# A change to a kernel

A Trainium2 kernel in raw Bass. Each change is traced through the code before it is run; then its result is given, and at the end why.

## The inputs

From the reference program:

~~~python
kernel_name = 'mk_macaron_d2_jaxref_r4_e44e8f'
~~~

The reference program's inputs, by name, type and shape:

~~~text
L0_attn_x: float32 [2, 2048, 256]
L0_attn_Wq: float32 [256, 256]
L0_attn_Wk: float32 [256, 256]
L0_attn_Wv: float32 [256, 256]
L0_attn_Wff: float32 [256, 256]
L0_attn_bff: float32 [256]
L0_ffn_gate_w: float32 [6, 256]
L0_ffn_gate_b: float32 [6]
L0_ffn_ew1: float32 [6, 256, 256]
L0_ffn_ew2: float32 [6, 256, 256]
L0_ffn_ew3: float32 [6, 256, 256]
L0_ffn_fc1: float32 [256, 256]
L0_ffn_fc2: float32 [256, 256]
L0_ffn_fc3: float32 [256, 256]
L1_attn_w_q: float32 [256, 256]
L1_attn_w_k: float32 [256, 256]
L1_attn_w_v: float32 [256, 256]
L1_attn_w_o: float32 [256, 256]
L1_attn_rel_emb: float32 [65, 16]
L1_ffn_wf: float32 [256, 256]
L1_ffn_uf: float32 [256, 256]
L1_ffn_bf: float32 [256]
L1_ffn_wi: float32 [256, 256]
L1_ffn_ui: float32 [256, 256]
L1_ffn_bi: float32 [256]
L1_ffn_wc: float32 [256, 256]
L1_ffn_uc: float32 [256, 256]
L1_ffn_bc: float32 [256]
L1_ffn_wo: float32 [256, 256]
L1_ffn_uo: float32 [256, 256]
L1_ffn_bo: float32 [256]
L1_ffn_in_c: float32 [256]
~~~

## The kernel

This version passes the check below. Parts that the changes do not touch are left out, as marked.

~~~python
from contextlib import ExitStack
import numpy as np
import concourse.bass as bass
from concourse import mybir
ALU = mybir.AluOpType
ACT = mybir.ActivationFunctionType
F32 = mybir.dt.float32
BF16 = mybir.dt.bfloat16
F32R = mybir.dt.float32r
AX_X = mybir.AxisListType.X
P = 128
D = 256
C = D // P
NB, S = 2, 2048
TOK = NB * S
TT = TOK // P
BLK = 512
TB = BLK // P
# ... lines 19 to 21 left out
H, DH = 16, 16
HC = P // DH
# ... lines 24 to 26 left out
        self.nc, self.io = nc, io
# ... lines 28 to 35 left out
        first = [n for n in nums if n - 1 not in nums]
        after = [n + 1 for n in nums if n + 1 not in nums]
# ... lines 38 to 47 left out
    def sb(name, shape, dt=F32):
        return ctx.enter_context(nc.sbuf_tensor(name, shape, dt))
    k.X = sb("X", [P, TT, D])
    k.xn = sb("xn", [P, 2, TB, D])
# ... lines 52 to 55 left out
    k.psum = ctx.enter_context(nc.psum_tensor("psum", [P, 8, BLK], F32))
# ... lines 57 to 59 left out
    def sb(name, shape):
        return ctx.enter_context(k.nc.sbuf_tensor(f"{name}{n}", shape, F32))
# ... lines 62 to 70 left out
        self.xn = sem("ln_xn")
# ... lines 72 to 113 left out
        for half in range(2):
            body(it * 2 + half, half, False)
    for half in range(2):
# ... lines 117 to 121 left out
        for half in range(2):
            body(it * 2 + half, half, False)
    for half in range(2):
# ... lines 125 to 127 left out
        for half in range(2):
            body(it * 2 + half, half, 2)
    for half in range(2):
        body(blocks - 2 + half, half, 1 - half)
def load_stage(k, ctx):
    nc, io = k.nc, k.io
# ... lines 134 to 146 left out
def moe_stage(k, ctx, run):
    nc, io = k.nc, k.io
    sem = lambda name: k.semaphore(f"moe{run}_{name}")
    with ExitStack() as local:
        def sb(name, shape, dt=F32):
            return local.enter_context(nc.sbuf_tensor(f"moe{run}_{name}", shape, dt))
        NW = 3 * C * D
# ... lines 154 to 176 left out
        s_w = sem("weights")
# ... lines 178 to 196 left out
        with nc.Block() as block:
            @block.sync
            def _(sp):
                sp.wait_ge(s_zero, 1)
                sp.dma_start(gwT[:, :, :], io["gwT"][:, :, :]).then_inc(s_w, 16)
                sp.dma_start(gb[:, :], io["gb"][:, :]).then_inc(s_w, 16)
                sp.dma_start(tie[:, :], io["tie"][:, :]).then_inc(s_w, 16)
                for e in range(E + 1):
# ... lines 205 to 212 stand in the diff
                ln.pool_rstd(pool, 0, 0)
                def blockwise(n, half, last):
# ... lines 215 to 223 left out
            def _(pe):
                def transpose(n, half, c):
                    if c == 0:
                        pe.wait_ge(ln.xn, n + 1)
# ... lines 228 to 331 left out
            def _(dve):
# ... lines 333 to 394 left out
                def split(e):
                    dve.wait_ge(w_hi, e + 1)
                    part = slice(e * NW, (e + 1) * NW)
# ... lines 398 to 400 left out
                dve.wait_ge(s_w, 16 * 3)
# ... lines 402 to 423 left out
NH = NB * H
KT = S // P
QB = S // BLK
REL = 32
BAND = REL + P
SKEW = BAND + 1
NEG = -1e18
GROUP = 4
VW = DH + 1
VP = 32
def batch(n):
    return n // (NBLK // NB)
def within(n):
    return n % (NBLK // NB)
# ... lines 438 to 444 stand in the diff
    k.RD = dram(k, "reciprocals", (NH, S))
# ... lines 446 to 461 stand in the diff
    with ExitStack() as local:
        def sb(name, shape, dt=F32):
            return local.enter_context(nc.sbuf_tensor(f"qkvc_{name}", shape, dt))
        NW = 3 * C * D
        HW = H // 2 * REL
# ... lines 467 to 471 left out
        cs = sb("rope", [P, 2, S])
# ... lines 473 to 476 left out
        hmask = sb("hmask", [P, HC])
# ... lines 478 to 482 left out
        s_w = sem("weights")
# ... lines 484 to 496 left out
        W_DMAS = 5
        with nc.Block() as block:
            @block.sync
            def _(sp):
                sp.dma_start(w_in[:, :], io["attn1_w"][:, 0:NW]).then_inc(s_w, 16)
                sp.dma_start(cs[:, :, :], io["rope"][:, :, :]).then_inc(s_w, 16)
                sp.dma_start(hmask[:, :], io["hmask"][:, :]).then_inc(s_w, 16)
                sp.dma_start(relt[:, :, :], io["relT"][:, :, :]).then_inc(s_w, 16)
                row = io["rel"][0:1, :].unsqueeze(1).to_broadcast([P, H, DH])
                sp.dma_start(rel0row[:, :, :], row).then_inc(s_w, 16)
                def store(n, u):
                    kind, e = u // 2, u % 2
                    sp.wait_ge(lo_ready, n * NU + u + 1)
                    dst = k.QC[kind][:, e, bass.ds(batch(n) * H, H), :, bass.ds(within(n) * BLK, BLK)]
                    sp.dma_start(dst.rearrange("t h p c -> (h p) t c"), parts[:, u, :, :].bitcast(F32)).then_inc(s_parts[u], 16)
                def store_rel(n, half):
                    sp.wait_ge(b_free, 2 + n * 2 + 2)
                    dst = k.TD[bass.ds(batch(n) * H, H), :, bass.ds(within(n) * TB, TB), :].rearrange("h p t j -> p h (t j)")
# ... lines 515 to 707 left out
PARTS_ROWS = 3 * DH
TILE_ROWS = 64
FULL_BANKS = 3
WIDE = 2 * BLK
# ... lines 712 to 715 left out
def qkv_full_stage(k, ctx, V):
    nc, io = k.nc, k.io
    sem = lambda name: k.semaphore(f"qkvf_{name}")
    with ExitStack() as local:
        def sb(name, shape, dt=F32):
            return local.enter_context(nc.sbuf_tensor(f"qkvf_{name}", shape, dt))
        NW = 3 * C * D
# ... lines 723 to 729 left out
        s_w = sem("weights")
# ... lines 731 to 743 left out
                def store(n, u):
                    kind, m = u // C, u % C
                    sp.wait_ge(lo_ready, CREDIT + n * NU + u + 1)
                    dst = k.QF[kind][:, bass.ds(batch(n) * D + m * P, P), bass.ds(within(n) * BLK, BLK)]
                    sp.dma_start(dst.rearrange("t p c -> p t c"), parts[:, u, :, :].bitcast(F32)).then_inc(s_parts[u], 16)
# ... lines 749 to 871 left out
def heads_full_stage(k, ctx, V):
    nc, io = k.nc, k.io
    sem = lambda name: k.semaphore(f"full_{name}")
    with ExitStack() as local:
        def sb(name, shape, dt=F32):
            return local.enter_context(nc.sbuf_tensor(f"full_{name}", shape, dt))
# ... lines 878 to 881 left out
        osb = sb("out", [P, 2, BLK])
        mx = sb("tops", [P, 2, KT, 2])
        mm = sb("top", [P, 2, KT])
        rows = sb("rows", [KT, 2, P], F32R)
# ... lines 886 to 899 left out
        pv_done = sem("pv_done")
# ... lines 901 to 906 left out
        o_free = sem("o_free")
        o_stored = [sem(f"o_stored{r}") for r in range(2)]
# ... lines 909 to 912 left out
        def far_of(p):
            return p if p < ROW_AT else p - 1
        def segment(q, left):
            out = [(1, (q + 1) % 4, p) for p in range(AHEAD, SEG)] if left else []
            if left > 1:
                out += [(2, (q + 2) % 4, p) for p in range(AHEAD) if p != ROW_AT]
            return out
        ROW_KT = (SEG - AHEAD + ROW_AT) // 2 - 1
        with nc.Block() as block:
            @block.sync
            def _(sp):
                def load(i, q):
                    sp.wait_ge(pv_done, i * KT + KT)
                    row = bass.ds(i * DH, DH)
                    for base in (0, TILE_ROWS):
                        sp.dma_start(q_sb[base:base + 2 * DH, q, :].bitcast(F32), k.QF[0][0:2, row, :]).then_inc(qk_loaded[q], 16)
                        sp.dma_start(q_sb[base + 2 * DH:base + 3 * DH, q, :].bitcast(F32), k.QF[0][0, row, :]).then_inc(qk_loaded[q], 16)
                        sp.dma_start(k_sb[base:base + DH, q, :].bitcast(F32), k.QF[1][0, row, :]).then_inc(qk_loaded[q], 16)
                        sp.dma_start(k_sb[base + DH:base + 3 * DH, q, :].bitcast(F32), k.QF[1][0:2, row, :]).then_inc(qk_loaded[q], 16)
                def row_load(i, q):
                    sp.wait_ge(row_done, 1 + i + 1)
                    for base in (0, TILE_ROWS):
                        at = base + PARTS_ROWS
                        dst = q_sb[at:at + 1, q, :].bitcast(F32)
                        sp.dma_start(dst, rows[:, q % 2, :].bitcast(F32)).then_inc(row_loaded[q], 16)
                def store(j, r):
                    sp.wait_ge(o_free, 1 + j + 1)
                    for b in range(QB):
                        cols = slice(b * BLK, (b + 1) * BLK)
                        sp.dma_start(k.ND[bass.ds(j * DH, DH), cols], osb[32 * b:32 * b + DH, r, :]).then_inc(o_stored[r], 16)
                        sp.dma_start(k.DD[bass.ds(j, 1), cols], osb[32 * b + DH:32 * b + VW, r, :]).then_inc(o_stored[r], 16)
# ... lines 944 to 952 left out
                def body(i, q):
                    load(i + 3, (q + 3) % 4)
                    store(i - 1, (q + 1) % 2)
                    row_load(i + 1, (q + 1) % 4)
# ... lines 957 to 971 left out
                def body(i, q, left):
                    pool.wait_ge(pv_done, PVC + (i - 1) * KT)
                    src = V[:, bass.ds(i // H, 1), bass.ds(i % H, 1), :, :].rearrange("p a b t d -> p (a b t) d")
                    nc.gpsimd.tensor_copy(vh[:, q % 2, :, 0:DH], src).then_inc(vh_ready, 1)
# ... lines 976 to 1057 left out
                def exps(i, q, kt, units):
                    if units[0] == 0:
                        act.wait_ge(pv_done, PVC + i * KT + kt - 3)
                    for n in units:
                        u = kt * NQ + n
                        act.wait_ge(s_ready, i * NS + u + 1)
                        nc.scalar.activation(pT[:, kt % 4, n * BLK:(n + 1) * BLK], k.psum[:, bank(q, u), :],
                                             ACT.Exp).then_inc(p_ready, 1)
# ... lines 1066 to 1068 left out
                def out(i, r):
                    act.wait_ge(pv_done, PVC + (i + 1) * KT)
                    act.wait_ge(o_stored[r], 16 * (1 + 2 * QB * (i // 2)))
                    nc.scalar.copy(osb[:, r, :], k.psum[:, 7, :]).then_inc(o_free, 1)
                row(0, 0)
                exps(0, 0, 0, (0, 1, 2))
                def body(i, q, left):
                    exps(i, q, 0, (3,))
                    for kt in range(1, KT):
                        exps(i, q, kt, range(NQ))
                        if left and kt == ROW_KT + 1:
                            act.wait_ge(row_loaded[(q + 3) % 4], 32 * ((i + 3) // 4 + (q + 3) % 4 // 3))
                            row(i + 1, (q + 1) % 4)
                    if left:
                        exps(i + 1, (q + 1) % 4, 0, (0, 1, 2))
                    out(i, q % 2)
                full_heads_loop(act, body)
            @block.vector
            def _(dve):
# ... lines 1088 to 1113 left out
                def body(i, q, left):
                    for ahead, h, p in segment(q, left):
                        if p == 1 and ahead == 2:
                            top(i + 1, (q + 1) % 4)
                        far(i + ahead, h, p)
                    if left == 1:
                        top(i + 1, (q + 1) % 4)
                full_heads_loop(dve, body)
NSTEP = KT // 2
# ... lines 1123 to 1131 left out
def step_maxima(n):
    small, large = n, KT - 1 - n
    far = lambda t: max(t * P - REL, 0)
    first = min(far(large), WIDE)
# ... lines 1136 to 1138 left out
    at, second = 0, []
    for t, lo, hi, entry in rest:
        second.append((t, lo, hi, at, entry))
        at = BLK if hi - lo <= BLK else hi - lo
# ... lines 1143 to 1151 left out
def heads_causal_stage(k, ctx, V):
    nc, io = k.nc, k.io
    sem = lambda name: k.semaphore(f"causal_{name}")
    with ExitStack() as local:
        def sb(name, shape, dt=F32):
            return local.enter_context(nc.sbuf_tensor(f"causal_{name}", shape, dt))
        q_sb = sb("q", [P, 4, S], F32R)
        k_sb = sb("k", [P, 4, S], F32R)
# ... lines 1160 to 1174 stand in the diff
        SEG = NF + 1
        LOADS = 8
        PVC = 4 * NSTEP
        PC = NS
        UNITS = [step_units(n) for n in range(NSTEP)]
        MAXIMA = [u for n in range(NSTEP) for u in step_maxima(n)]
# ... lines 1181 to 1186 stand in the diff
        const = sem("const")
        s_ready = sem("s_ready")
        p_ready = sem("p_ready")
        pv_done = sem("pv_done")
# ... lines 1191 to 1193 left out
        mm_ready = sem("mm_ready")
        row_ready = sem("row_ready")
# ... lines 1196 to 1202 stand in the diff
            return 4 + (q + u) % FULL_BANKS
        def slot(q, p):
            return 2 * ((q * SEG + p) % 2)
        def far_of(p):
            return p if p < ROW_AT else p - 1
# ... lines 1208 to 1218 stand in the diff
                out += [(2, (q + 2) % 4, p) for p in range(LEAD) if p != ROW_AT]
            return out
        SIDE = (0, 1, 1, 0, 1)
        ROW_STEP = (SEG - LEAD + ROW_AT + 2) // 3 - 1
# ... lines 1223 to 1247 stand in the diff
                        at = base + PARTS_ROWS
                        dst = q_sb[at:at + 1, q, :].bitcast(F32)
# ... lines 1250 to 1292 stand in the diff
                for q in (2, 3):
                    nc.gpsimd.memset(k_sb[:, q, :].bitcast(F32), 1.0).then_inc(ones, 1)
                pool.wait_ge(const, 1)
                def gather(i, q):
                    pool.wait_ge(pv_done, PVC + (i - 1) * NSTEP)
                    src = V[:, bass.ds(i // H, 1), bass.ds(i % H, 1), :, :].rearrange("p a b t d -> p (a b t) d")
                    nc.gpsimd.tensor_copy(vh[:, q % 2, :, 0:DH], src).then_inc(vh_ready, 1)
                def store_band(i, n):
                    pool.wait_ge(m_free, 2 + i * NF + 3 * n + 3)
                    dst = k.PB[bass.DynSlice(i * KT + n, 2, KT - 1 - 2 * n), 0:P * BAND].rearrange("t (r c) -> r t c", c=BAND)
                    pool.dma_start(dst, band_pair(n)).then_inc(band_stored[n], 16)
                gather(0, 0)
                for p in range(SEG):
                    if p != ROW_AT and far_of(p) % 3 == 2:
                        store_band(0, far_of(p) // 3)
                for p in range(LEAD):
                    if p != ROW_AT and far_of(p) % 3 == 2:
                        store_band(1, far_of(p) // 3)
# ... lines 1311 to 1319 stand in the diff
            @block.tensor
            def _(pe):
                def score(i, q, n, x):
# ... lines 1323 to 1333 left out
                    at = slice(base, base + PARTS_ROWS + 1)
# ... lines 1335 to 1339 left out
                def bias(q, n, x):
                    kt, lo, hi = UNITS[n][x]
                    b = bank(q, n * NU + x)
                    for t, diagonal in unit_bias(UNITS[n][x]):
                        at = (t - lo) * P
# ... lines 1345 to 1352 left out
                def weighted(i, q, n):
                    pe.wait_ge(p_ready, PC + i * NS + (n + 1) * NU)
                    if n == 0:
                        pe.wait_ge(vh_ready, i + 1)
                        pe.wait_ge(o_free, i + 1)
                    for kt in (n, KT - 1 - n):
                        for j in range(QB):
                            tiles = range(kt + (j - kt) % QB, KT, QB)
                            if not tiles:
                                continue
                            first = place(n, tiles[0], kt)
# ... lines 1364 to 1366 left out
                    last.then_inc(pv_done, 1)
# ... lines 1368 to 1414 left out
                def body(i, q, left):
                    ring = segment(q, left)
                    for n in range(NSTEP):
# ... lines 1418 to 1421 left out
                        more = n + 1 < NSTEP or left
# ... lines 1423 to 1440 left out
            def _(act):
                act.sem_inc(p_ready, PC)
                act.sem_inc(o_free, 1)
                act.sem_inc(row_done, 1)
                def exps(i, q, n, units):
                    if units[0] == 0:
                        act.wait_ge(pv_done, PVC + i * NSTEP + n - 1)
                    for x in units:
                        u = n * NU + x
                        kt, lo, hi = UNITS[n][x]
                        first = place(n, lo, kt)
                        act.wait_ge(s_ready, i * NS + u + 1)
                        dst = pT[:, n % 2, first:first + hi - lo, :].rearrange("p t c -> p (t c)")
                        nc.scalar.activation(dst, k.psum[:, bank(q, u), 0:(hi - lo) * P], ACT.Exp).then_inc(p_ready, 1)
# ... lines 1455 to 1477 stand in the diff
                dve.sem_inc(pv_done, PVC)
                dve.sem_inc(m_free, 2)
                for q in (0, 1):
# ... lines 1481 to 1489 stand in the diff
                    kind, pieces = MAXIMA[u]
                    dve.wait_ge(m_ready, i * NF + u + 1)
# ... lines 1492 to 1494 left out
                            last = nc.vector.reduce_max(mx[:, r, t, entry:entry + 1], both[:, off:off + hi - lo], AX_X)
                    else:
# ... lines 1497 to 1505 stand in the diff
                                                                  bt[:, q, t, c0:BAND], 1.0, -3e38, ALU.add, ALU.max,
                                                                  mx[:, r, t, 2:3])
                    last.then_inc(m_free, 1)
                def tops(i, q, first=False):
# ... lines 1510 to 1513 left out
                    if not first:
# ... lines 1515 to 1534 stand in the diff
def alloc_big(k, ctx):
    n = k.scratch = k.scratch + 1
    k.big = ctx.enter_context(k.nc.sbuf_tensor(f"big{n}", [P, 19 * 1024], F32))
def full_attention(k, ctx):
    alloc_full_attention(k, ctx)
    with ExitStack() as local:
        V = local.enter_context(k.nc.sbuf_tensor("full_values", [P, NB, H, KT, DH], F32))
# ... lines 1542 to 1548 left out
def project_full_stage(k, ctx):
    nc, io = k.nc, k.io
    sem = lambda name: k.semaphore(f"proj0_{name}")
    big = k.big
    at = [0]
    def take(n):
        at[0] += n
        return big[:, at[0] - n:at[0]]
    w = take(C * D).rearrange("p (c f) -> p c f", c=C)
    num = take(2 * C * BLK).rearrange("p (r c n) -> p r c n", r=2, c=C)
    rd = take(2 * C * BLK).rearrange("p (r c n) -> p r c n", r=2, c=C)
# ... lines 1560 to 1580 stand in the diff
            sp.dma_start(k.RD.rearrange("i (b c) -> (i b) c", b=QB), rec).then_inc(s_rec, 16)
            sp.wait_ge(s_rec, 32)
            def load(n, half):
                sp.wait_ge(o_ready, (n + 1) * C)
                cols = bass.ds(within(n) * BLK, BLK)
# ... lines 1586 to 1592 stand in the diff
        @block.tensor
        def _(pe):
# ... lines 1595 to 1605 stand in the diff
                    for t2 in range(2):
                        t = 2 * pair + t2
                        for c in range(C):
                            last_mm = nc.tensor.matmul(k.psum[:, 4 + pair, t2 * D:(t2 + 1) * D],
# ... lines 1610 to 1614 left out
        def _(dve):
            dve.sem_inc(o_ready, 2 * C)
            dve.sem_inc(y_free, 2)
            dve.wait_ge(s_rec, 16)
# ... lines 1619 to 1630 stand in the diff
                                            ALU.add).then_inc(s_b, 1)
                    dve.wait_ge(s_b, n * 2 + pair + 1)
                    dve.wait_ge(y_ready, 4 + n * 2 + pair + 1)
                    nc.vector.tensor_tensor(tiles, k.psum[:, 4 + pair, :].rearrange("p (t n) -> p t n", t=2), tiles,
                                            ALU.add).then_inc(y_free, 1)
            looped(dve, NBLK, blockwise)
def project_causal_stage(k, ctx):
    nc, io = k.nc, k.io
    sem = lambda name: k.semaphore(f"proj1_{name}")
    with ExitStack() as local:
        def sb(name, shape, dt=F32):
            return local.enter_context(nc.sbuf_tensor(f"proj1_{name}", shape, dt))
        w = sb("w", [P, C, D])
        num = sb("num", [P, 2, C, BLK])
        rd = sb("recip", [P, 2, C, BLK])
        o = sb("o", [P, 2, C, BLK])
        sm = sb("sum", [P, C, BLK])
        rec = sb("rec", [P, BLK])
# ... lines 1649 to 1653 left out
        jmask = sb("jmask", [P, GROUP])
        dbig = sb("dbig", [P, GROUP, DH])
        s_w, s_rec, s_rc = sem("weights"), sem("recip_dma"), sem("recip")
        s_top = sem("tops")
        s_ld = [sem(f"loaded{r}") for r in range(2)]
# ... lines 1659 to 1664 left out
        o_ready = sem("o_ready")
        y_ready, y_free = sem("y_ready"), sem("y_free")
        W_DMAS = 3 + GROUP
# ... lines 1668 to 1674 stand in the diff
                def band(n, half):
                    sp.wait_ge(tp_ready, (n + 1) * TB)
                    for t in range(TB):
                        tile = bass.DynSlice(batch(n) * H * KT + within(n) * TB + t, H, KT)
                        src = k.PB[tile, 1:1 + P * SKEW].rearrange("h (r c) -> r h c", c=SKEW)[:, :, 0:REL]
                        sp.dma_start(wt[:, half, t, :].rearrange("p (h j) -> p h j", h=H), src).then_inc(s_wt[half], 16)
# ... lines 1681 to 1689 stand in the diff
                wv = io["attn1_w"].rearrange("p (k x) -> p k x", x=C * D)
                sp.dma_start(w[:, :, :].rearrange("p c f -> p (c f)"), wv[:, 3, :]).then_inc(s_w, 16)
                for g in range(GROUP):
                    sp.dma_start(rel[g * REL:(g + 1) * REL, :], io["rel"][1:1 + REL, :]).then_inc(s_w, 16)
                sp.dma_start(rel0[:, :], io["rel"][0:1, :].to_broadcast([P, DH])).then_inc(s_w, 16)
                sp.dma_start(jmask[:, :], io["jmask"][:, :]).then_inc(s_w, 16)
                sp.wait_ge(s_rc, 1)
                sp.dma_start(k.RD.rearrange("i (b c) -> (i b) c", b=QB), rec[:, :]).then_inc(s_rec, 16)
                sp.wait_ge(s_rec, 32)
# ... lines 1699 to 1706 left out
            def _(pe):
                pe.sem_inc(tp_ready, 2 * TB)
                pe.wait_ge(s_w, 16 * W_DMAS)
# ... lines 1710 to 1726 left out
                def out(n, half):
                    pe.wait_ge(o_ready, 2 * C + (n + 1) * C)
                    for pair in range(2):
                        pe.wait_ge(y_free, n * 2 + pair + 1)
                        for t2 in range(2):
                            t = 2 * pair + t2
                            for c in range(C):
                                last = nc.tensor.matmul(k.psum[:, 4 + pair, t2 * D:(t2 + 1) * D],
                                                        o[:, half, c, t * P:(t + 1) * P], w[:, c, :],
                                                        start=(c == 0), stop=(c == C - 1))
                        last.then_inc(y_ready, 1)
# ... lines 1738 to 1749 left out
            def _(act):
# ... lines 1751 to 1754 left out
                def copy(n, t):
                    act.wait_ge(tp_ready, 2 * TB + n * TB + t + 1)
                    if t == 0:
                        act.wait_ge(ex_ready, 2 * C + (n - 1) * C)
                    nc.scalar.copy(wT[:, :, t * P:(t + 1) * P],
                                   k.psum[:, 6 + t % 2, :].rearrange("p (g n) -> p g n", n=P)).then_inc(tp_free, 1)
# ... lines 1761 to 1774 left out
            def _(dve):
                dve.sem_inc(o_ready, 2 * C)
                dve.sem_inc(y_free, 2)
                def lower(n, half):
                    dve.wait_ge(s_wt[half], 16 * TB * (n // 2 + 1))
                    for t in range(TB):
                        scores = wt[:, half, t, :].rearrange("p (h j) -> p h j", h=H)
# ... lines 1782 to 1788 stand in the diff
                    dve.wait_ge(y_ready, n * 2 + 2)
                    for c in range(C):
                        dve.wait_ge(sum_done, C + n * C + c + 1)
                        nc.vector.tensor_tensor(o[:, half, c, :], sm[:, c, :], rd[:, half, c, :], ALU.mult).then_inc(o_ready, 1)
                def update(n):
                    for pair in range(2):
                        tiles = k.X[:, bass.ds(n * TB + 2 * pair, 2), :]
                        dve.wait_ge(y_ready, 4 + n * 2 + pair + 1)
                        nc.vector.tensor_tensor(tiles, k.psum[:, 4 + pair, :].rearrange("p (t n) -> p t n", t=2), tiles,
# ... lines 1798 to 1801 left out
                dve.wait_ge(s_rec, 16)
                nc.vector.reciprocal(rec[:, :], rec[:, :]).then_inc(s_rc, 1)
                dve.wait_ge(s_w, 16 * W_DMAS)
                nc.vector.tensor_tensor(rel[:, :], rel[:, :], rel0[:, :], ALU.subtract).then_inc(s_rel, 1)
                dve.wait_ge(s_rel, 1)
                nc.vector.tensor_tensor(dbig[:, :, :], rel[:, :].unsqueeze(1).to_broadcast([P, GROUP, DH]),
                                        jmask[:, :].unsqueeze(2).to_broadcast([P, GROUP, DH]), ALU.mult).then_inc(s_rel, 1)
# ... lines 1809 to 1817 left out
def lstm_stage(k, ctx, run):
    nc, io = k.nc, k.io
    sem = lambda name: k.semaphore(f"lstm{run}_{name}")
    big = k.big
    at = [0]
    def take(n):
        at[0] += n
        return big[:, at[0] - n:at[0]]
# ... lines 1826 to 1841 left out
    s_w, s_b0 = sem("weights"), sem("b0")
# ... lines 1843 to 1847 left out
    o_ready = sem("o_ready")
# ... lines 1849 to 1851 left out
    with nc.Block() as block:
# ... lines 1853 to 1953 left out
        def _(dve):
# ... lines 1955 to 1987 left out
            def blockwise(n, r, last):
# ... lines 1989 to 1993 left out
                for i in range(NO):
                    dve.wait_ge(o_ready, n * NO + i + 1)
                    nc.vector.tensor_tensor(pre[:, i % 2, :].rearrange("p (t n) -> p t n", t=2),
                                            k.psum[:, 6 + i % 2, :].rearrange("p (t n) -> p t n", t=2),
                                            bo.unsqueeze(1).to_broadcast([P, 2, D]), ALU.add).then_inc(pre_done, 1)
# ... lines 1999 to 2003 left out
    nc, io = k.nc, k.io
# ... lines 2005 to 2025 left out
def causal_attention(k, ctx):
    with ExitStack() as local:
        V = local.enter_context(k.nc.sbuf_tensor("causal_values", [P, NB, H, KT, DH], F32))
# ... lines 2029 to 2033 left out
def lstm(run):
    def stage(k, ctx):
        with ExitStack() as local:
            alloc_scratch(k, local)
            lstm_stage(k, ctx, run)
    return stage
STAGES = [moe(0), full_attention, moe(1), lstm(0), causal_attention, lstm(1)]
def _tables():
    f = np.float32
    inv = (f(1.0) / f(10000.0) ** (np.arange(0, DH, 2, dtype=f) / f(DH))).astype(f)
    ang = np.outer(np.arange(S, dtype=f), inv).astype(f)
    cos, sin = np.cos(ang).astype(f), np.sin(ang).astype(f)
# ... lines 2046 to 2056 stand in the diff
    return np.ascontiguousarray(w.reshape(n, C, P, o).transpose(2, 0, 1, 3).reshape(P, n * C * o))
def kernel(**inputs):
# ... lines 2059 to 2086 left out
    maps, io = {}, {}
# ... lines 2088 to 2090 left out
        io[name] = nc.dram_tensor(f"in_{name}", v.shape, _mybir.dt.from_np(v.dtype), kind="ExternalInput").ap()
# ... lines 2092 to 2095 left out
~~~

## The check

Each version is built for the chip and then run in the instruction-level simulator with its race detector on. The run must end, and the outputs must be finite and agree with the reference within bounds. A version can fail by a data race, a semaphore race, a deadlock, NaN or inf, wrong values, a read of memory that it has not written, or a refusal by the build. The simulator fills memory that was never written with NaN and refuses most reads of bytes that still belong to an earlier tile.

## Change 1, to the kernel above

~~~diff
--- before.py
+++ after.py
@@ -205,8 +205,6 @@
                     if e >= 2:
                         sp.wait_ge(w_lo, e - 1)
                     sp.dma_start(w_in[:, e % 2, :], io["moe_w"][:, e * NW:(e + 1) * NW]).then_inc(s_in[e % 2], 16)
-                if run == 1:
-                    fill_bias_tiles(k, sp)
             @block.gpsimd
             def _(pool):
                 nc.gpsimd.memset(pT[:, :, :], 0.0).then_inc(s_zero, 1)
@@ -438,7 +436,8 @@
 def dram(k, name, shape, dt=F32):
     return k.nc.dram_tensor(name, shape, dt, kind="Internal").ap()
 HALF = DH // 2
-FILLS = 4
+BIAS_ROW = KT * BAND + 1
+PAIRS = 4
 def alloc_attention(k, ctx):
     k.ND = dram(k, "out_heads", (NH * DH, S))
     k.DD = dram(k, "denominators", (NH, S))
@@ -446,16 +445,9 @@
     k.QC = [dram(k, f"rot_parts{m}", (2, 2, NH, HALF, S)) for m in range(2)]
     k.MD = dram(k, "row_tops", (NH, P, KT))
     k.TD = dram(k, "rel_scores", (NH, P, KT, REL))
-    k.BB = dram(k, "bias_tiles", (NH * KT * P * SKEW + SKEW,))
+    k.BB = dram(k, "bias_tiles", (NH * P * BIAS_ROW + 1,))
+    k.OD = dram(k, "causal_heads", (NH, VW, S))
     k.PB = dram(k, "band_scores", (NH * KT, P * SKEW + 4))
-    k.filled = k.nc.alloc_semaphore(name="bias_filled")
-def fill_bias_tiles(k, sp):
-    n = NH // FILLS
-    for i in range(FILLS):
-        tiles = k.BB[0:NH * KT * P * SKEW].rearrange("(t x) -> t x", x=P * SKEW)
-        dst = tiles[i * n * KT:(i + 1) * n * KT, 0:P * BAND]
-        src = k.io["bias0"][0:1, :].to_broadcast([n * KT, P * BAND])
-        sp.dma_start(dst, src).then_inc(k.filled, 16)
 def qkv_causal_stage(k, ctx, V):
     nc, io = k.nc, k.io
     sem = lambda name: k.semaphore(f"qkvc_{name}")
@@ -1160,15 +1152,19 @@
         bt = sb("bias", [P, 4, KT, BAND])
         pT = sb("probs", [P, 2, KT + 1, P])
         vh = sb("vh", [P, 2, KT, VP])
-        osb = sb("out", [P, 2, BLK])
+        osb = sb("out", [P, BLK])
         mx = sb("tops", [P, 2, KT, 3])
         top = sb("top", [P, 2, KT])
         turn = sb("turn", [P, 2, NSTEP])
         mm = sb("top_short", [P, 2, KT], F32R)
         rows = sb("rows", [KT, 2, P], F32R)
         negI = sb("negident", [P, P])
-        tail = sb("band_tail", [P, 4, BAND])
-        head = k.xn[:, :, :, :].rearrange("p a b c -> p (a b c)")[:, 0:(KT - 4) * BAND].rearrange("p (t c) -> p t c", c=BAND)
+        HALF_ROW = KT // 2 * BAND
+        skew_rows = sb("skew_rows", [P, HALF_ROW + 1])
+        spare = k.xn[:, :, :, :].rearrange("p a b c -> p (a b c)")
+        bands = spare[:, 0:2 * PAIRS * BAND].rearrange("p (t c) -> p t c", c=BAND)
+        compact = spare[:, 2 * PAIRS * BAND:2 * PAIRS * BAND + KT * REL].rearrange("p (t j) -> p t j", j=REL)
+        mask = spare[:, 2 * PAIRS * BAND + KT * REL:(2 * PAIRS + 1) * BAND + KT * REL]
         NU = 5
         NS = NSTEP * NU
         NF = 3 * NSTEP
@@ -1181,6 +1177,10 @@
         assert all(len(u) == NU for u in UNITS)
         qk_loaded = [sem(f"qk_loaded{q}") for q in range(4)]
         bt_loaded = [sem(f"bt_loaded{q}") for q in range(4)]
+        mask_loaded = sem("mask_loaded")
+        mask_set = sem("mask_set")
+        rel_loaded = sem("rel_loaded")
+        spread_done = sem("spread_done")
         skewed = sem("skewed")
         row_loaded = [sem(f"row_loaded{q}") for q in range(4)]
         ones = sem("ones")
@@ -1196,7 +1196,7 @@
         row_done = sem("row_done")
         vh_ready = sem("vh_ready")
         o_free = sem("o_free")
-        o_stored = [sem(f"o_stored{r}") for r in range(2)]
+        o_stored = sem("o_stored")
         mm_stored = [sem(f"mm_stored{r}") for r in range(2)]
         band_stored = [sem(f"band_stored{n}") for n in range(NSTEP)]
         def bank(q, u):
@@ -1208,11 +1208,9 @@
         def place(n, t, kt):
             return t + 1 if kt == n else t - kt
         def band_tile(n, i):
-            o = 2 * n + i
-            return head[:, o, :] if o < KT - 4 else tail[:, o - (KT - 4), :]
+            return bands[:, 2 * (n % PAIRS) + i, :]
         def band_pair(n):
-            o = 2 * n
-            return head[:, o:o + 2, :] if o < KT - 4 else tail[:, o - (KT - 4):o - (KT - 4) + 2, :]
+            return bands[:, 2 * (n % PAIRS):2 * (n % PAIRS) + 2, :]
         def segment(q, left):
             out = [(1, (q + 1) % 4, p) for p in range(LEAD, SEG)] if left else []
             if left > 1:
@@ -1223,25 +1221,26 @@
         with nc.Block() as block:
             @block.sync
             def _(sp):
-                def skew(i):
-                    rows = k.BB[1:1 + NH * KT * P * SKEW].rearrange("(h t p c) -> h t p c", h=NH, t=KT, p=P)
-                    dst = rows[bass.ds(i, 1), :, :, 0:REL].rearrange("a t p j -> p (a t) j")
-                    src = k.TD[bass.ds(i, 1), :, :, :].rearrange("a p t j -> p (a t) j")
-                    sp.dma_start(dst, src).then_inc(skewed, 16)
-                def load(i, q, ahead=True):
-                    sp.wait_ge(pv_done, i * NSTEP + NSTEP)
+                def load_rel(i):
+                    if not isinstance(i, int) or i > 0:
+                        sp.wait_ge(spread_done, 2 * i)
+                    sp.dma_start(compact[:, :, :], k.TD[bass.ds(i, 1), :, :, :].rearrange("a p t j -> p (a t) j")).then_inc(rel_loaded, 16)
+                def skew(i, part):
+                    sp.wait_ge(spread_done, 2 * i + part + 1)
+                    lines = k.BB[1:1 + NH * P * BIAS_ROW].rearrange("(h p x) -> h p x", h=NH, p=P)
+                    dst = lines[bass.ds(i, 1), :, part * HALF_ROW:(part + 1) * HALF_ROW + part].rearrange("a p x -> (a p) x")
+                    sp.dma_start(dst, skew_rows[:, 0:HALF_ROW + part]).then_inc(skewed, 16)
+                def load_bias(i, q):
+                    heads = k.BB[0:NH * P * BIAS_ROW].rearrange("(h x) -> h x", h=NH)
+                    src = heads[bass.ds(i, 1), 0:P * KT * BAND].rearrange("a (r t c) -> (a r) t c", r=P, c=BAND)
+                    sp.dma_start(bt[:, q, :, :], src).then_inc(bt_loaded[q], 16)
+                def load(i, q):
                     head_rows = lambda part, x: k.QC[x][part, :, bass.ds(i, 1), :, :]
                     for base in (0, TILE_ROWS):
                         sp.dma_start(q_sb[base:base + 2 * DH, q, :].bitcast(F32), head_rows(slice(0, 2), 0)).then_inc(qk_loaded[q], 16)
                         sp.dma_start(q_sb[base + 2 * DH:base + 3 * DH, q, :].bitcast(F32), head_rows(0, 0)).then_inc(qk_loaded[q], 16)
                         sp.dma_start(k_sb[base:base + DH, q, :].bitcast(F32), head_rows(0, 1)).then_inc(qk_loaded[q], 16)
                         sp.dma_start(k_sb[base + DH:base + 3 * DH, q, :].bitcast(F32), head_rows(slice(0, 2), 1)).then_inc(qk_loaded[q], 16)
-                    sp.wait_ge(skewed, 16 * (i + 1))
-                    tiles = k.BB[0:NH * KT * P * SKEW].rearrange("(t x) -> t x", x=P * SKEW)
-                    src = tiles[bass.ds(i * KT, KT), 0:P * BAND]
-                    sp.dma_start(bt[:, q, :, :], src.rearrange("t (r c) -> r t c", c=BAND)).then_inc(bt_loaded[q], 16)
-                    if ahead:
-                        skew(i + 1)
                 def row_load(i, q):
                     sp.wait_ge(row_done, 1 + i + 1)
                     for base in (0, TILE_ROWS):
@@ -1250,43 +1249,71 @@
                         sp.dma_start(dst, rows[:, q % 2, :].bitcast(F32)).then_inc(row_loaded[q], 16)
                     sp.dma_start(k.MD[bass.ds(i, 1), :, :].rearrange("a p t -> (a p) t"),
                                  mm[:, q % 2, :].bitcast(F32)).then_inc(mm_stored[q % 2], 16)
-                def store(j, r):
+                def store(j):
                     sp.wait_ge(o_free, 1 + j + 1)
                     for b in range(QB):
-                        cols = lambda x: x.rearrange("r (b j n) -> r b j n", j=QB, n=P)[:, :, b, :]
-                        blocks = lambda x: x.rearrange("r (b n) -> r b n", n=P)
-                        sp.dma_start(cols(k.ND[bass.ds(j * DH, DH), :]), blocks(osb[32 * b:32 * b + DH, r, :])).then_inc(o_stored[r], 16)
-                        sp.dma_start(cols(k.DD[bass.ds(j, 1), :]), blocks(osb[32 * b + DH:32 * b + VW, r, :])).then_inc(o_stored[r], 16)
+                        dst = k.OD[bass.ds(j, 1), :, :].rearrange("a r (m b n) -> (a r) m b n", b=QB, n=P)[:, :, b, :]
+                        src = osb[32 * b:32 * b + VW, :].rearrange("r (m n) -> r m n", n=P)
+                        sp.dma_start(dst, src).then_inc(o_stored, 16)
+                sp.sem_inc(o_stored, 16 * QB)
                 for r in range(2):
-                    sp.sem_inc(o_stored[r], 16)
                     sp.sem_inc(mm_stored[r], 16)
                 sp.sem_inc(row_loaded[3], 32)
-                sp.wait_ge(k.filled, 16 * FILLS)
-                skew(0)
+                sp.dma_start(mask, io["bias0"][:, :]).then_inc(mask_loaded, 16)
+                load_rel(0)
                 sp.wait_ge(ones, 4)
-                for q in range(3):
-                    load(q, q)
+                load(0, 0)
+                skew(0, 0)
+                skew(0, 1)
+                load_rel(1)
+                load(1, 1)
+                sp.wait_ge(skewed, 32)
+                load_bias(0, 0)
+                skew(1, 0)
+                skew(1, 1)
+                load_rel(2)
+                load(2, 2)
+                sp.wait_ge(skewed, 64)
+                load_bias(1, 1)
+                skew(2, 0)
+                skew(2, 1)
+                load_rel(3)
+                sp.wait_ge(skewed, 96)
+                load_bias(2, 2)
                 row_load(0, 0)
                 load(3, 3)
+                skew(3, 0)
+                skew(3, 1)
+                load_rel(4)
+                sp.wait_ge(skewed, 128)
+                load_bias(3, 3)
+                skew(4, 0)
+                skew(4, 1)
+                load_rel(5)
                 row_load(1, 1)
-                def body(i, q):
-                    load(i + 3, (q + 3) % 4)
-                    store(i - 1, (q + 1) % 2)
-                    row_load(i + 1, (q + 1) % 4)
+                def body(i, q, left):
+                    if left > 2:
+                        sp.wait_ge(skewed, 32 * (i + 4))
+                        sp.wait_ge(pv_done, (i + 3) * NSTEP + NSTEP)
+                        load(i + 3, (q + 3) % 4)
+                        load_bias(i + 3, (q + 3) % 4)
+                    if left > 3:
+                        skew(i + 4, 0)
+                    store(i - 1)
+                    if left > 3:
+                        skew(i + 4, 1)
+                    if left > 4:
+                        load_rel(i + 5)
+                    if left:
+                        row_load(i + 1, (q + 1) % 4)
                 with sp.Fori(0, NH // 4 - 2) as it:
                     for q in (1, 2, 3, 4):
-                        body(it * 4 + q, q % 4)
-                for i in range(NH - 7, NH - 3):
-                    load(i + 3, (i + 3) % 4, i + 4 < NH)
-                    store(i - 1, (i - 1) % 2)
-                    row_load(i + 1, (i + 1) % 4)
-                for i in range(NH - 3, NH):
-                    store(i - 1, (i - 1) % 2)
-                    if i + 1 < NH:
-                        row_load(i + 1, (i + 1) % 4)
-                store(NH - 1, (NH - 1) % 2)
+                        body(it * 4 + q, q % 4, 5)
+                for i in range(NH - 7, NH):
+                    body(i, i % 4, NH - 1 - i)
+                store(NH - 1)
+                sp.wait_ge(o_stored, 16 * QB * (NH + 1))
                 for r in range(2):
-                    sp.wait_ge(o_stored[r], 16 * (1 + 2 * QB * NH // 2))
                     sp.wait_ge(mm_stored[r], 16 * (1 + NH // 2))
             @block.gpsimd
             def _(pool):
@@ -1311,9 +1338,6 @@
                 def body(i, q, left):
                     if left:
                         gather(i + 1, (q + 1) % 4)
-                    for ahead, h, p in segment(q, left):
-                        if far_of(p) % 3 == 2:
-                            store_band(i + ahead, far_of(p) // 3)
                 full_heads_loop(pool, body)
                 for n in range(NSTEP):
                     pool.wait_ge(band_stored[n], 16 * NH)
@@ -1455,23 +1479,23 @@
                 def row(i, q):
                     act.wait_ge(row_ready, i + 1)
                     nc.scalar.copy(rows[:, q % 2, :], k.psum[0:KT, slot((q + 1) % 4, ROW_AT), 0:P]).then_inc(row_done, 1)
-                def out(i, r):
+                def out(i):
                     act.wait_ge(pv_done, PVC + (i + 1) * NSTEP)
-                    act.wait_ge(o_stored[r], 16 * (1 + 2 * QB * (i // 2)))
-                    nc.scalar.copy(osb[:, r, :], k.psum[:, 7, :]).then_inc(o_free, 1)
+                    act.wait_ge(o_stored, 16 * QB * (i + 1))
+                    nc.scalar.copy(osb[:, :], k.psum[:, 7, :]).then_inc(o_free, 1)
                 row(0, 0)
                 exps(0, 0, 0, (0, 1, 2))
                 def body(i, q, left):
                     for n in range(NSTEP):
-                        exps(i, q, n, (3, 4))
                         if left and n == ROW_STEP + 1:
                             act.wait_ge(row_loaded[(q + 3) % 4], 32 * ((i + 3) // 4 + (q + 3) % 4 // 3))
                             row(i + 1, (q + 1) % 4)
+                        exps(i, q, n, (3, 4))
                         if n + 1 < NSTEP:
                             exps(i, q, n + 1, (0, 1, 2))
                     if left:
                         exps(i + 1, (q + 1) % 4, 0, (0, 1, 2))
-                    out(i, q % 2)
+                    out(i)
                 full_heads_loop(act, body)
             @block.vector
             def _(dve):
@@ -1481,9 +1505,12 @@
                     nc.vector.memset(k_sb[:, q, :].bitcast(F32), 1.0).then_inc(ones, 1)
                 nc.vector.memset(vh[:, :, :, DH + 1:VP], 0.0)
                 nc.vector.memset(vh[:, :, :, DH:DH + 1], 1.0).then_inc(const, 1)
-                nc.vector.memset(band_tile(0, 0)[:, 0:REL], NEG)
                 nc.vector.memset(mx[:, :, :, :], -3e38)
+                nc.vector.memset(skew_rows[:, HALF_ROW:HALF_ROW + 1], 0.0)
                 nc.vector.tensor_scalar(negI[:, :], k.ident[:, :], -1.0, None, ALU.mult).then_inc(const, 2)
+                dve.wait_ge(mask_loaded, 16)
+                wide = skew_rows[:, 0:HALF_ROW].rearrange("p (t c) -> p t c", c=BAND)
+                nc.vector.tensor_copy(wide, mask.unsqueeze(1).to_broadcast([P, KT // 2, BAND])).then_inc(mask_set, 1)
                 def far(i, q, p, first=False):
                     u = far_of(p)
                     r, b = q % 2, slot(q, p)
@@ -1497,9 +1524,14 @@
                         n = u // 3
                         if n == 0:
                             dve.wait_ge(bt_loaded[q], 16 * (i // 4 + 1))
-                        if not first:
-                            dve.wait_ge(band_stored[n], 16 * i)
-                        nc.vector.memset(turn[:, r, n:n + 1], 0.0)
+                        if n >= PAIRS:
+                            dve.wait_ge(band_stored[n - PAIRS], 16 * (i + 1))
+                        elif not first:
+                            dve.wait_ge(band_stored[n + PAIRS], 16 * i)
+                        if n == 0:
+                            nc.vector.memset(band_tile(0, 0)[:, 0:REL], NEG)
+                        else:
+                            nc.vector.memset(turn[:, r, n:n + 1], 0.0)
                         for side, t in enumerate(pieces):
                             c0 = 0 if t else REL
                             last = nc.vector.tensor_tensor_reduce(band_tile(n, side)[:, c0:BAND], k.psum[:, b + side, c0:BAND],
@@ -1515,20 +1547,38 @@
                         dve.wait_ge(row_done, i)
                     dve.wait_ge(mm_stored[r], 16 * (i // 2 + 1))
                     nc.vector.tensor_copy(mm[:, r, :], top[:, r, :]).then_inc(mm_ready, 1)
+                def spread(i, part):
+                    if part == 0:
+                        dve.wait_ge(rel_loaded, 16 * (i + 1))
+                    if not isinstance(i, int) or i + part > 0:
+                        dve.wait_ge(skewed, 16 * (2 * i + part))
+                    nc.vector.memset(skew_rows[:, HALF_ROW:HALF_ROW + 1], 0.0)
+                    wide = skew_rows[:, 0:HALF_ROW].rearrange("p (t c) -> p t c", c=BAND)
+                    tiles = slice(part * KT // 2, (part + 1) * KT // 2)
+                    nc.vector.tensor_copy(wide[:, :, 0:REL], compact[:, tiles, :]).then_inc(spread_done, 1)
+                dve.wait_ge(mask_set, 1)
+                for i in range(3):
+                    spread(i, 0)
+                    spread(i, 1)
                 dve.wait_ge(const, 3)
                 for p in range(SEG):
                     if p != ROW_AT:
                         far(0, 0, p, True)
+                spread(3, 0)
                 for p in range(LEAD):
                     if p == 1:
                         tops(0, 0, True)
                     if p != ROW_AT:
                         far(1, 1, p)
+                spread(3, 1)
                 def body(i, q, left):
-                    for ahead, h, p in segment(q, left):
+                    more = not isinstance(i, int) or i + 4 < NH
+                    for at, (ahead, h, p) in enumerate(segment(q, left)):
                         if p == 1 and ahead == 2:
                             tops(i + 1, (q + 1) % 4)
                         far(i + ahead, h, p)
+                        if at in (2, 8) and more:
+                            spread(i + 4, at // 8)
                     if left == 1:
                         tops(i + 1, (q + 1) % 4)
                 full_heads_loop(dve, body)
@@ -1560,21 +1610,19 @@
     o = take(2 * C * BLK).rearrange("p (r c n) -> p r c n", r=2, c=C)
     rec = take(BLK)
     bias = take(D)
-    spread = take(P)
     s_w, s_rec, s_rc = sem("weights"), sem("recip_dma"), sem("recip")
     s_ld = [sem(f"loaded{r}") for r in range(2)]
-    rb_ready = sem("rb_ready")
     o_ready = sem("o_ready")
     y_ready = sem("y_ready")
     y_free = sem("y_free")
     s_b = sem("bias_added")
-    W_DMAS = 3
+    W_DMAS = 2
+    LD = 16 * (1 + C)
     with nc.Block() as block:
         @block.sync
         def _(sp):
             wv = io["attn0_w"].rearrange("p (k x) -> p k x", x=C * D)
             sp.dma_start(big[:, 0:C * D], wv[:, 3, :]).then_inc(s_w, 16)
-            sp.dma_start(spread[0:HC, :], io["spread"][:, :]).then_inc(s_w, 16)
             sp.dma_start(bias, io["bff"][0:1, :].to_broadcast([P, D])).then_inc(s_w, 16)
             sp.dma_start(rec, k.DD.rearrange("i (b c) -> (i b) c", b=QB)).then_inc(s_rec, 16)
             sp.wait_ge(s_rc, 1)
@@ -1586,7 +1634,9 @@
                 src = k.ND[bass.ds(batch(n) * D, D), cols]
                 sp.dma_start(num[:, half, :, :], src.rearrange("(c p) n -> p c n", p=P)).then_inc(s_ld[half], 16)
                 src = k.RD[bass.ds(batch(n) * H, H), cols]
-                sp.dma_start(rd[0:HC, half, :, :], src.rearrange("(c h) n -> h c n", h=HC)).then_inc(s_ld[half], 16)
+                for c in range(C):
+                    every = src[c * HC:(c + 1) * HC, :].unsqueeze(1).to_broadcast([HC, DH, BLK])
+                    sp.dma_start(rd[:, half, c, :], every).then_inc(s_ld[half], 16)
             with sp.Fori(0, NBLK // 2) as it:
                 for half in range(2):
                     load(it * 2 + half, half)
@@ -1595,11 +1645,6 @@
             pe.sem_inc(y_ready, 4)
             pe.wait_ge(s_w, 16 * W_DMAS)
             def blockwise(n, half, last):
-                pe.wait_ge(s_ld[half], 32 * (n // 2 + 1))
-                for c in range(C):
-                    pe.wait_ge(o_ready, 2 * C + (n - 1) * C + c + 1)
-                    nc.tensor.matmul(k.psum[:, c, :], spread[0:HC, :], rd[0:HC, half, c, :],
-                                     start=True, stop=True).then_inc(rb_ready, 1)
                 pe.wait_ge(o_ready, 2 * C + (n + 1) * C)
                 for pair in range(2):
                     pe.wait_ge(y_free, n * 2 + pair + 1)
@@ -1619,12 +1664,11 @@
             nc.vector.reciprocal(rec, rec).then_inc(s_rc, 1)
             dve.wait_ge(s_w, 16 * W_DMAS)
             def blockwise(n, half, last):
-                dve.wait_ge(s_ld[half], 32 * (n // 2 + 1))
+                dve.wait_ge(s_ld[half], LD * (n // 2 + 1))
                 for c in range(C):
-                    dve.wait_ge(rb_ready, n * C + c + 1)
                     if c == 0:
                         dve.wait_ge(y_ready, 4 + (n - 1) * 2)
-                    nc.vector.tensor_tensor(o[:, half, c, :], k.psum[:, c, :], num[:, half, c, :], ALU.mult).then_inc(o_ready, 1)
+                    nc.vector.tensor_tensor(o[:, half, c, :], rd[:, half, c, :], num[:, half, c, :], ALU.mult).then_inc(o_ready, 1)
                 for pair in range(2):
                     tiles = k.X[:, bass.ds(n * TB + 2 * pair, 2), :]
                     nc.vector.tensor_tensor(tiles, tiles, bias.unsqueeze(1).to_broadcast([P, 2, D]),
@@ -1668,7 +1712,7 @@
         with nc.Block() as block:
             @block.sync
             def _(sp):
-                sp.dma_start(rec[:, :], k.DD.rearrange("i (b c) -> (i b) c", b=QB)).then_inc(s_rec, 16)
+                sp.dma_start(rec[:, :], k.OD[:, DH, :].rearrange("i (b c) -> i b c", b=QB)).then_inc(s_rec, 16)
                 for b in range(NB):
                     src = k.MD[b * H:(b + 1) * H, :, :].rearrange("h p t -> p h t")
                     sp.dma_start(tops[:, b * H:(b + 1) * H, :], src).then_inc(s_top, 16)
@@ -1681,9 +1725,9 @@
                 def load(n, half):
                     sp.wait_ge(o_ready, (n + 1) * C)
                     cols = bass.ds(within(n) * BLK, BLK)
-                    src = k.ND[bass.ds(batch(n) * D, D), cols]
-                    sp.dma_start(num[:, half, :, :], src.rearrange("(c p) n -> p c n", p=P)).then_inc(s_ld[half], 16)
                     for c in range(C):
+                        src = k.OD[bass.ds(batch(n) * H + c * HC, HC), 0:DH, cols]
+                        sp.dma_start(num[:, half, c, :], src).then_inc(s_ld[half], 16)
                         src = k.RD[bass.ds(batch(n) * H + c * HC, HC), cols].unsqueeze(1).to_broadcast([HC, DH, BLK])
                         sp.dma_start(rd[:, half, c, :], src).then_inc(s_ld[half], 16)
                 band(0, 0)
@@ -1782,7 +1826,7 @@
                         top = tops[:, bass.ds(batch(n) * H, H), bass.ds(within(n) * TB + t, 1)].to_broadcast([P, H, REL])
                         nc.vector.tensor_tensor(scores, scores, top, ALU.subtract).then_inc(lower_done, 1)
                 def combine(n, half):
-                    dve.wait_ge(s_ld[half], 48 * (n // 2 + 1))
+                    dve.wait_ge(s_ld[half], 64 * (n // 2 + 1))
                     for c in range(C):
                         dve.wait_ge(ex_ready, 2 * C + n * C + c + 1)
                         nc.vector.tensor_tensor(sm[:, c, :], k.psum[:, 2 + c, :], num[:, half, c, :], ALU.add).then_inc(sum_done, 1)
@@ -2046,11 +2090,10 @@
     pair = np.arange(P) % HALF
     rope = np.stack([cos.T[pair], sin.T[pair]], axis=1).astype(f)
     r, c = np.arange(P)[:, None], np.arange(BAND)[None, :]
-    mask = np.where(c - REL > r, f(NEG), f(0)).astype(f).reshape(1, P * BAND)
+    mask = np.where((c >= REL) & (c < BAND - 1 - r), f(NEG), f(0)).astype(f)
     hm = (np.arange(P)[:, None] // HALF % HC == np.arange(HC)[None, :]).astype(f)
-    spread = np.ascontiguousarray((np.arange(P)[None, :] // DH == np.arange(HC)[:, None]).astype(f))
     jm = (np.arange(P)[:, None] // REL == np.arange(GROUP)[None, :]).astype(f)
-    return {"rope": rope, "bias0": mask, "hmask": hm, "jmask": jm, "spread": spread}
+    return {"rope": rope, "bias0": mask, "hmask": hm, "jmask": jm}
 def _feature_major(ws):
     w = np.stack([np.asarray(x).T for x in ws])
     n, i, o = w.shape
~~~

### Trace

1. Hunks in order.
- moe stage: drops the `fill_bias_tiles` call from the sync queue.
- `alloc_attention`: `k.BB` takes rows of `BIAS_ROW` = 16*160+1 = 2561; adds `k.OD`; drops `k.filled` and the fill helper.
- Causal buffers: `osb` has one slot; adds `skew_rows` [P, 1281]; `bands`, `compact` and `mask` are views of `k.xn`.
- New semaphores `mask_loaded`, `mask_set`, `rel_loaded`, `spread_done`; `o_stored` becomes single.
- `band_tile`/`band_pair` become a ring of 4 pairs.
- Sync queue: `load_rel`, `skew(i, part)`, `load_bias`, `store(j)`, and a new prologue and body.
- Pool queue: the body loses its `segment` loop with `store_band`.
- Activation: `out(i)` uses one slot; the `row` call moves before `exps(i, q, n, (3, 4))`.
- Vector: mask copy, ring waits in `far`, `spread`, and a body with two spreads.
- project_full: reciprocals are broadcast by DMA, so the spread matmul and `rb_ready` go.
- project_causal: reads `k.OD`; the load count becomes 64.
- Tables: `mask` is [P, BAND] and "spread" goes.

2. Views of `xn`. It holds 2*4*256 = 2048 floats. `bands` takes 8*160 = 1280, `compact` 512 (to 1792), `mask` 160 (to 1952). They are disjoint and inside the tensor.

3. Space. The growth is -640 floats (`tail`) -512 (`osb`) +1281 (`skew_rows`) = +129 floats, or 516 bytes. The printed residents, in bytes, are X 32768, xn 8192, V 32768, q and k 65536, bt 40960, pT 17408, vh 4096, osb 2048, `skew_rows` 5124, and about 2240 for mx, top, turn, mm, rows and negI. That is 211140. The Trainium skill's SBUF page gives about 208 KiB usable, 212992 bytes. The identity and other persistent tensors are declared in lines left out, so the total cannot be formed and gives no verdict.

4. Does `skew_rows` get overwritten under a DMA? `spread(i, part)` waits `skewed` ≥ 16*(2i+part). For (0,0) nothing is in flight; for (0,1) it waits 16; for (3,0) 96. `skew(i, part)` waits `spread_done` ≥ 2i+part+1. Each skew DMA finishes before the next spread writes, so only one increments `skewed` at a time, and every wait names the full count the DMA page asks for.

5. `compact`: `load_rel(i)` waits `spread_done` ≥ 2i, meaning both halves of head i-1 have been read, and `spread(i, 0)` waits `rel_loaded` ≥ 16*(i+1). This pairing is closed.

6. Skew contents. Line p starts at 1+p*2561; a read row r starts at r*2560. Column k of row r is thus x = k-1-r of line r. When k ≤ r it falls in line r-1 at x = 2560+k-r, and k = r meets the zeroed last float. The mask is zero for c ≥ 159-r and for c < REL, which are overwritten, so wrapped positions read zero. Every head after the first reads its element 0 from the preceding head's last float, written by `skew(i-1, 1)`.

7. `BB[0]` has no writer now. Head 0 loads it into `bt[0, 0, 0, 0]`. On VectorE, `c0 = 0 if t else REL` skips that column for tile 0. The slice used by PE `bias` is in lines left out, so this remains a minor open point; tile 0 has no key tile to its left that would need those columns.

8. Prologue waits. `load(0..3)` lost the `pv_done` wait, which for i ≤ 3 asked at most 4*NSTEP = PVC = 32, already supplied by `dve.sem_inc(pv_done, PVC)`. `row_load(0, 0)` needs `tops(0, 0, True)`, preceded on VectorE by `spread(3, 0)`; that needs `load_rel(3)` and `skewed` ≥ 96, both issued ahead of `row_load(0, 0)`. No cycle there.

9. The band ring. In `far`, for the `n = u // 3` kind, the waits are `dve.wait_ge(band_stored[n - PAIRS], 16 * (i + 1))` for n ≥ 4 and `dve.wait_ge(band_stored[n + PAIRS], 16 * i)` otherwise, except in head 0. Head 0, n = 4 needs `band_stored[0]` ≥ 16, met by the pool prologue's `store_band(0, 0)`. Head 1, n = 0 needs `band_stored[4]` ≥ 16, also met by head 0's stores.

10. Who supplies the later increments? `band_stored[n]` is raised only in `store_band`, by 16 per call. The pool prologue calls it for head 0 over all SEG = 25 positions, and for head 1 over `range(LEAD)`. The body afterwards is
`if left: gather(i + 1, (q + 1) % 4)` and nothing else. The removed lines were the calls for the rest of head 1 and for heads 2 to 15.

11. Could another queue have taken those calls over? The sync body issues `load`, `load_bias`, `skew`, `store`, `load_rel` and `row_load`, none touching `band_stored` or `k.PB`. No added line calls `store_band`. An unchanged hidden line cannot be adding them: `store_band` is a local function of the pool closure, whose body is printed in full.

12. Counts. After the prologue each `band_stored[n]` is at most 32 (16 if its position lies at or past LEAD). Head 2, n = 4 asks `band_stored[0]` ≥ 48 and head 3, n = 0 asks `band_stored[4]` ≥ 48. Neither can be reached, and an earlier stop comes in head 1 or 2 wherever the n concerned lies past LEAD. VectorE therefore stops. Independently, the pool's ending `pool.wait_ge(band_stored[n], 16 * NH)` asks 256 against at most 32.

13. Effect of the stop. VectorE no longer raises `m_free` or `mm_ready`; the row and score chain stalls, the sync queue stalls at `row_load` or `skewed`, and the Block cannot end. This holds on every schedule.

14. Remaining places. `out(i)` waits `o_stored` ≥ 64*(i+1), and `store(j)` adds 4*16 over an initial 64, so the single slot is protected. In project_full each load adds 16 for num plus 32 for two `rd` copies = 48 = `LD`. In project_causal two channels times two DMAs give 64. Only VectorE reads `num`/`rd` in project_full, so PE losing its `s_ld` wait leaves nothing open; `o_ready` still gates its matmuls.

15. Weighing. The skew and single-slot hand-offs are closed. The space sum and `BB[0]` rest on unseen lines. The certain fault is the missing `store_band` calls: waits on `band_stored` stay unmet, so a hang is expected.

Verdict before the run: it deadlocks (chance of passing: 3 in 100).

### Result

The version produced NaN or inf.

~~~text
NonfiniteError: bias_tiles has 1 nan elements, 0.00030517578125%
~~~

## Trying a fix

Step 7 found it: `bias_tiles` is `k.BB`, and one of the 327680 elements `load_bias(0, 0)` reads, 0.00030517578125%, is unwritten `BB[0]`. A repair writes zero there before `load_bias`. Steps 10 to 12 found the missing `store_band` calls, a second fault, mended too.

~~~diff
--- before.py
+++ after.py
@@ -1261,4 +1261,5 @@
                 sp.sem_inc(row_loaded[3], 32)
                 sp.dma_start(mask, io["bias0"][:, :]).then_inc(mask_loaded, 16)
+                sp.dma_start(k.BB[0:1].rearrange("(a x) -> a x", a=1), io["bias0"][0:1, 0:1]).then_inc(mask_loaded, 16)
                 load_rel(0)
                 sp.wait_ge(ones, 4)
@@ -1339,4 +1340,7 @@
                     if left:
                         gather(i + 1, (q + 1) % 4)
+                    for ahead, h, p in segment(q, left):
+                        if far_of(p) % 3 == 2:
+                            store_band(i + ahead, far_of(p) // 3)
                 full_heads_loop(pool, body)
                 for n in range(NSTEP):
@@ -1509,5 +1513,5 @@
                 nc.vector.memset(skew_rows[:, HALF_ROW:HALF_ROW + 1], 0.0)
                 nc.vector.tensor_scalar(negI[:, :], k.ident[:, :], -1.0, None, ALU.mult).then_inc(const, 2)
-                dve.wait_ge(mask_loaded, 16)
+                dve.wait_ge(mask_loaded, 32)
                 wide = skew_rows[:, 0:HALF_ROW].rearrange("p (t c) -> p t c", c=BAND)
                 nc.vector.tensor_copy(wide, mask.unsqueeze(1).to_broadcast([P, KT // 2, BAND])).then_inc(mask_set, 1)
~~~

`bias0[0, 0]` is zero, and `BB[0]` receives it under `mask_loaded`. The wait for 32 covers both DMAs and precedes `spread_done`, `skewed` and so `load_bias(0, 0)`. The restored calls raise every `band_stored[n]` to 256, in the order in which `far` asks. The risk is the moved `row` call on the Activation queue, whose partner on the tensor queue is left out, and the unknown SBUF total; the build did pass. Chance of passing: 77 in 100.

The patched version passed the check.

The passing run confirms the zero write with its wait and the restored calls together; neither hunk was run alone, and the patched version was not run on a chip. It cures both faults and gives up only the removal of the pool loop. The mask copy now also waits for the small DMA. The forecast's "to 256" is false: `NH = NB * H` is 32, so the count reaches 512.

## Why change 1 failed

The deciding rule is the check's own: memory never written is filled with NaN, and a DMA that reads such memory as float32 fails. It holds for a DMA that only loads the element. Before the change `fill_bias_tiles` wrote its tiles from `k.BB[0:...]`, which covered element 0, and the sync queue waited for `k.filled`; the old `skew` also began at 1.

The second fault has the rule of counts: a wait for at least a count needs increments that reach it. `store_band` is the only raiser of `band_stored`, and the pool body's `segment` loop had supplied the calls after the prologue.

Whether a chip would be harmed by element 0 is unclear. The DVE reduction skips this column (`c0 = 0 if t else REL`), but the slice PE takes in `bias` is not printed.

The trace in hindsight. Step 7 saw the unwritten element, then set it aside as a "minor open point", as if only a use by PE or VectorE could matter. The check's fill rule and `load_bias`'s start at 0 showed before the run that the load is enough.

Step 15 made the same mistake by resting `BB[0]` on unseen lines and ranking the hang first. `load_bias(0, 0)` sits in the sync prologue, while the first `band_stored` wait that can starve is in head 1 or later. On VectorE, head 0's `far` with n = 0 waits for that load first: `dve.wait_ge(bt_loaded[q], ...)`.

The fault of steps 9 to 12 is sound by the code: after the prologue each `band_stored[n]` is at most 32, against 48 and finally 512. Two numbers are wrong there: `NH = NB * H` is 32, so the removed calls served heads up to 31, not 15 as step 10 says, and the pool's ending wait asks 16 * 32 = 512, not the 256 of step 12. The conclusion of those steps does not change. No run showed that hang. The patched version does not have it, because its pool body has the `segment` loop with `store_band` again.

To carry over. When a bulk fill is removed and replaced by shifted writes, compare all the elements read with those written, the first and last included, and treat an unwritten element that a DMA loads as a failure under a NaN-filling check even if no later use is visible.
